# A change to a kernel

A Trainium2 kernel in Tile. Each change is traced through the code before it is run; then its result is given, and at the end why.

## The inputs

The reference program's inputs, by name, type and shape:

~~~text
x: float32 [625, 768]
src: int32 [20625]
dst: int32 [20625]
L0_gnn_W: float32 [768, 768]
L0_gnn_b: float32 [768]
L0_ffn_norm1_w: float32 [768]
L0_ffn_norm3_w: float32 [768]
L0_ffn_gate_w: float32 [8, 768]
L0_ffn_w1: float32 [8, 1024, 768]
L0_ffn_b1: float32 [8, 1024]
L0_ffn_w2: float32 [8, 768, 1024]
L0_ffn_b2: float32 [8, 768]
L0_ffn_w3: float32 [8, 1024, 768]
L0_ffn_b3: float32 [8, 1024]
L0_ffn_fc1_w: float32 [2048, 768]
L0_ffn_fc1_b: float32 [2048]
L0_ffn_fc2_w: float32 [768, 2048]
L0_ffn_fc2_b: float32 [768]
L1_gnn_W_fc: float32 [64, 64]
L1_gnn_attn_l: float32 [12, 64]
L1_gnn_attn_r: float32 [12, 64]
L1_gnn_W_res: float32 [64, 64]
L1_ffn_norm_w: float32 [768]
L1_ffn_router_w: float32 [8, 768]
L1_ffn_gate_w: float32 [8, 1536, 768]
L1_ffn_up_w: float32 [8, 1536, 768]
L1_ffn_down_w: float32 [8, 768, 1536]
~~~

## The kernel

This version passes the check below. Parts that the changes do not touch are left out, as marked.

~~~python
import numpy as np
import concourse.bass as bass
import concourse.tile as tile
from concourse import mybir
from concourse.bass import ds
from concourse.masks import make_identity
F32 = mybir.dt.float32
F16 = mybir.dt.float16
BF16 = mybir.dt.bfloat16
I32 = mybir.dt.int32
U32 = mybir.dt.uint32
AF = mybir.ActivationFunctionType
OP = mybir.AluOpType
AX = mybir.AxisListType
PSUM = bass.MemoryType.PSUM
ENG = mybir.EngineType
P = 128
N = 625
T = 5
NT = T * P
D = 768
C6 = D // P
HF = D // 2
H = 12
DH = 64
NE = 8
EDGES = 20625
ECH = 164
EPN = EDGES // N
WN = 25
NW = N // WN
SLACK = 8
WS = 256.0
IWS = 1.0 / WS
# ... lines 35 to 37 left out
BASES = [sum(CAPS[:r]) for r in range(NE)]
OVF0 = 4096.0
ROWS = NT + P
NF = {"0": 8, "1": 12}
AHEAD = 5
AGB = 4
FAF = 1
LOADS = 6
MAN = 1
GM = 1
S0 = 2
S1 = 3
S2 = 2
# ... lines 51 to 56 stand in the diff
    for r, cap in enumerate(caps):
        out.append([(o, min(P, cap - o)) for o in range(0, cap, P)])
    return out
class Kern:
    def __init__(self, tc, A, caps=None, slack=SLACK):
        self.tc, self.nc, self.A = tc, tc.nc, A
        self.caps = list(caps or CAPS)
        self.bases = [sum(self.caps[:r]) for r in range(NE)]
        self.slots = sum(self.caps)
        self.blocks = blocks_of(self.caps)
        self.block_ids, n = [], 0
        for b in self.blocks:
            self.block_ids.append(list(range(n, n + len(b))))
# ... lines 70 to 72 left out
    def bcast(self, ap, shape, axis):
        for a in sorted(axis if isinstance(axis, (list, tuple)) else [axis]):
            ap = ap.unsqueeze(a)
        return ap.to_broadcast(shape)
    def rsqrt(self, pool, v, n):
        ops, y = self.rsqrt_ops(pool, v, n)
        for f in ops:
            f()
        return y
    def rsqrt_ops(self, pool, v, n, out=None):
        y = pool.tile([P, n], F32, name="rq") if out is None else out
        return [lambda: self.nc.gpsimd.tensor_tensor(y, v, self.half[:, :n], op=OP.pow)], y
    def stats(self, pool, x, mv):
        nc = self.nc
        st = pool.tile([P, 2, 6], F32, name="bn")
        for i in range(2):
            nc.vector.bn_stats(st[:, i, :], x[:, i * HF:(i + 1) * HF])
        nc.vector.bn_aggr(mv, st)
    def split_w(self, st, h, l):
        nc = self.nc
        nc.scalar.activation(h, st, AF.Copy, scale=WS)
        nc.vector.scalar_tensor_tensor(l, st, WS, h, op0=OP.mult, op1=OP.subtract)
    def to_T(self, ps, tag, x, t, th, tl, bufs=2):
        nc = self.nc
        for g in range(2):
            pt = ps.tile([P, 512], F32, name=tag, bufs=bufs)
            for c in range(3):
                k = 3 * g + c
                nc.tensor.transpose(pt[:, c * P:(c + 1) * P], x[:, k * P:(k + 1) * P], self.idf)
            v = pt[:, :3 * P].rearrange("p (c n) -> p c n", c=3)
            hh = th[:, 3 * g:3 * g + 3, t * P:(t + 1) * P]
            nc.scalar.activation(hh, v, AF.Copy)
            nc.vector.tensor_tensor(tl[:, 3 * g:3 * g + 3, t * P:(t + 1) * P], v, hh, op=OP.subtract)
    def row(self, name, i):
        a = self.A["rows"]
        t = self.rows.tile([P, D], F32, name="row")
# ... lines 109 to 115 left out
        self.half = pool.tile([P, 2 * T], F32, name="half")
        nc.gpsimd.memset(self.half, -0.5)
        self.idf = pool.tile([P, P], F32, name="idf")
# ... lines 119 to 133 left out
        self.ones_f = pool.tile([P, P], F32, name="ones_f")
# ... lines 135 to 140 left out
        nc.vector.tensor_scalar(self.dummy, self.pidx, float(NT), None, op0=OP.add)
# ... lines 142 to 153 left out
    def gnn0(self, gb):
        tc, nc, A = self.tc, self.nc, self.A
        X = self.X
        with tc.tile_pool(name="g0", bufs=1, reuse_waits="tile") as g0, \
                tc.tile_pool(name="g0s", bufs=2, reuse_waits="tile") as sm, \
                tc.tile_pool(name="g0p", bufs=2, space=PSUM, reuse_waits="tile") as ps:
# ... lines 160 to 165 left out
                w = self.wst.tile([P, 2 * D], F32, name="wst")
# ... lines 167 to 169 left out
            key = g0.tile([P, ECH], F32, name="key")
            low = g0.tile([P, ECH], F16, name="low")
            q_i = g0.tile([P, 2, ECH], I32, name="q_i")
            xTh = g0.tile([P, C6, NT], F16, name="xTh")
            xTl = g0.tile([P, C6, NT], F16, name="xTl")
# ... lines 175 to 183 left out
            mv = g0.tile([P, T, 2], F32, name="mv")
            ve = g0.tile([P, T], F32, name="ve")
# ... lines 186 to 195 left out
                st["nm"] = nm = sm.tile([P, T], F32, name="nm")
# ... lines 197 to 200 left out
                st["xl", t] = xl = sm.tile([P, D], F32, name="xl")
# ... lines 202 to 204 left out
            def drops(k):
                for _ in range(min(k, len(drip))):
                    drip.pop(0)()
            def flip(t):
                xl = st.pop(("xl", t))
                for g in range(2):
                    st["fp", t, g] = pt = ps.tile([P, 512], F32, name="tp")
                    for c in range(3):
                        k = 3 * g + c
                        nc.tensor.transpose(pt[:, c * P:(c + 1) * P], xl[:, k * P:(k + 1) * P], self.idf)
                    nc.scalar.activation(xTh[:, 3 * g:3 * g + 3, t * P:(t + 1) * P],
                                         pt[:, :3 * P].rearrange("p (c n) -> p c n", c=3), AF.Copy)
# ... lines 217 to 236 left out
            def turn(w, lost=False):
                pt = ps.tile([P, 512], F32, name="tp")
                nc.tensor.transpose(pt[:, :P], Cw[:, w, :], self.idf)
                src = pt[:, :WN * T].rearrange("p (d q) -> p q d", q=T)
                ws = slice(w * WN, (w + 1) * WN)
                nc.scalar.activation(CTh[:, :, ws], src, AF.Copy)
                if lost:
                    nc.vector.tensor_tensor(CTl[:, :, ws], src, CTh[:, :, ws], op=OP.subtract)
# ... lines 245 to 379 left out
    def attention(self, xfT, gather):
        tc, nc, A = self.tc, self.nc, self.A
        X = self.X
        xTh, xTl = xfT
        w1n = self.row("norm1", 1)
        w3n = self.row("norm3", 2)
        with tc.tile_pool(name="at", bufs=1, reuse_waits="tile") as at, \
                tc.tile_pool(name="ats", bufs=2, side="right", reuse_waits="tile") as sm, \
                tc.tile_pool(name="atp", bufs=2, space=PSUM, reuse_waits="tile") as ps:
# ... lines 389 to 395 left out
            def moments(t):
                mv = sm.tile([P, 2], F32, name="mv")
                self.stats(sm, X[:, t, :], mv)
                ve = sm.tile([P, 2], F32, name="ve")
                nc.gpsimd.tensor_scalar(ve[:, 0:1], mv[:, 1:2], 1e-5, None, op0=OP.add)
                nc.gpsimd.tensor_scalar(ve[:, 1:2], mv[:, 1:2], 8.0 * (1.0 + 1e-5), 8.0 * 1e-10,
                                        op0=OP.mult, op1=OP.add)
                sh = self.cp.tile([P, 2, 2], F32, name=f"sh{t}")
                self.rsqrt_ops(sm, ve, 2, sh[:, 1, :])[0][0]()
                nc.gpsimd.tensor_scalar(sh[:, 0, :], sh[:, 1, :], mv[:, 0:1], -1.0, op0=OP.mult, op1=OP.mult)
                shifts.append(sh)
# ... lines 407 to 418 left out
                        pt = ps.tile([P, 4, 2 * P], F16, name="pt", bufs=3)
# ... lines 420 to 442 left out
            def drops(k):
                for _ in range(min(k, len(drip))):
                    drip.pop(0)()
# ... lines 446 to 452 left out
                nm = sm.tile([P, 1], F32, name="nm", bufs=4)
# ... lines 454 to 462 left out
            def flip(i):
                pr = pr3[:, i % 3, :]
                PTh = sm.tile([P, T, P], F16, name="PTh", bufs=3)
                PTl = sm.tile([P, T, P], F16, name="PTl", bufs=3)
                for lo, m in ((0, 3), (3, 2)):
                    drops(1)
                    pt = ps.tile([P, 4, P], F32, name="pt", bufs=3)
                    for j in range(m):
                        nc.tensor.transpose(pt[:, j, :], pr[:, (lo + j) * P:(lo + j + 1) * P], self.idf)
                    nc.scalar.activation(PTh[:, lo:lo + m, :], pt[:, :m, :], AF.Copy)
                    nc.vector.tensor_tensor(PTl[:, lo:lo + m, :], pt[:, :m, :], PTh[:, lo:lo + m, :],
                                            op=OP.subtract)
                st["pt", i] = PTh, PTl
# ... lines 476 to 487 left out
                    rd = sm.tile([P, 4], F32, name="rd", bufs=3)
# ... lines 489 to 513 left out
                junk = sm.tile([P, D], F32, name="junk", bufs=1)
# ... lines 515 to 524 left out
                st["xf", t] = xf = sm.tile([P, D], F32, name="xf")
# ... lines 526 to 533 left out
            def turn(t):
                self.to_T(ps, "pt", st.pop(("xf", t)), t, xTh, xTl, 3)
# ... lines 536 to 554 left out
        xf = sm.tile([P, D], F32, name="xf")
# ... lines 556 to 559 left out
        tc, nc, A = self.tc, self.nc, self.A
        xTh, xTl = xfT
        R = {}
        big = self.rt
        def tl(shape, dt=F32, name="x"):
            return big.tile(shape, dt, name="rt_" + name)
        gst = tl([P, C6, NE], F32, "gst")
        nc.sync.dma_start(gst, A["gate_" + key])
        gw = tl([P, C6, 2, NE], F16, "gw")
# ... lines 569 to 571 left out
        pl = ps.tile([P, T, 2, NE], F32, name="xt", bufs=8 - AGB)
# ... lines 573 to 580 left out
        nc.vector.tensor_reduce(mx, lg, axis=AX.X, op=OP.max)
        nc.vector.tensor_tensor(lg, lg, self.bcast(mx, [P, T, NE], 2), op=OP.subtract)
# ... lines 583 to 585 left out
        nc.vector.tensor_reduce(sm_, pe, axis=AX.X, op=OP.add)
        nc.vector.reciprocal(sm_, sm_)
        nc.vector.tensor_tensor(pe, pe, self.bcast(sm_, [P, T, NE], 2), op=OP.mult)
        top = tl([P, T, NE], F32, "top")
# ... lines 590 to 605 left out
        sel = tl([P, T, NE], F16, "sel")
        nc.vector.tensor_tensor(sel, oh[:, 0], oh[:, 1], op=OP.add)
        pp = ps.tile([P, T + 1, NE], F32, name="xt", bufs=8 - AGB)
# ... lines 609 to 614 left out
        cnt = pos[:, T, :]
# ... lines 616 to 621 left out
        nc.vector.tensor_reduce(rank, cube, axis=AX.X, op=OP.add)
# ... lines 623 to 633 left out
        nc.vector.tensor_reduce(order, cube2, axis=AX.X, op=OP.add)
# ... lines 635 to 639 left out
        nc.vector.tensor_tensor(ov, cnt, capE, op=OP.subtract)
# ... lines 641 to 644 left out
        nc.vector.tensor_reduce(nblk, steps, axis=AX.X, op=OP.add)
        nc.vector.tensor_tensor(cube, self.lt8, self.bcast(nblk, [P, NE, NE], 1), op=OP.mult)
        ovb = tl([P, NE], F32, "ovb")
        nc.vector.tensor_reduce(ovb, cube, axis=AX.X, op=OP.add)
        ovt = tl([P, 1], F32, "ovt")
        nc.vector.tensor_reduce(ovt, nblk, axis=AX.X, op=OP.add)
# ... lines 651 to 654 left out
        nc.vector.tensor_scalar(diff, ovb, float(P), OVF0, op0=OP.mult, op1=OP.add)
# ... lines 656 to 660 left out
        nc.vector.tensor_tensor(ge, ge, self.bcast(diff, [P, T, NE], 1), op=OP.mult)
# ... lines 662 to 686 left out
        pi = ps.tile([P, self.nb, 6], F32, name="xt", bufs=8 - AGB)
# ... lines 688 to 710 left out
        ws = tl([P, nb], F32, "ws" + suf)
# ... lines 712 to 724 left out
        nc, ps = self.nc, self.eps
        xh = self.xp.tile([P, C6, max(self.caps)], F16, name="xh")
        xl = self.xp.tile([P, C6, max(self.caps)], F16, name="xl")
        for ((o, n), b), xg in zip(zip(blocks, ids), xgs):
            for g in range(2):
                pt = ps.tile([P, 3, P], F32, name="xt", bufs=8 - AGB)
# ... lines 731 to 738 left out
        wst, whl = self.wpools[self.wi % len(self.wpools)]
        self.wi += 1
        st = wst.tile([P, 2 * D], F32, name="wst")
        h = whl.tile([P, 2 * D], F16, name="wh")
        l = whl.tile([P, 2 * D], F16, name="wl")
# ... lines 744 to 747 left out
        A, nf = self.A, NF[key]
# ... lines 749 to 769 left out
            self.st_[j] = st = self.wpools[j % len(self.wpools)][0].tile([P, 2 * D], F32, name="wst")
# ... lines 771 to 779 left out
            self.wl_[j] = l = self.wpools[j % len(self.wpools)][1].tile([P, 2 * D], F16, name="wl")
# ... lines 781 to 787 left out
    def stage1(self, key, bt, x, cap, after=None):
        nc, A, ps = self.nc, self.A, self.eps
        xh, xl = x
# ... lines 791 to 832 left out
    def stage2(self, key, h, cap):
        nc, A, ps = self.nc, self.A, self.eps
# ... lines 835 to 837 left out
        for d in range(C6):
            g, wh, wl = self.now()
            py = ps.tile([P, 2, 256], F32, name="ag", bufs=AGB)
            i = 0
            for f in range(nf):
                w = slice(f * P, (f + 1) * P)
                for a, b in ((wh, hh), (wh, hl), (wl, hh)):
                    nc.tensor.matmul(py[:, 0, :cap], a[:, w], b[:, f, :cap], start=i == 0, stop=i == 3 * nf - 1)
                    i += 1
            if bt is None:
                nc.scalar.activation(yT[:, d, :cap], py[:, 0, :cap], AF.Copy, scale=IWS)
            else:
                nc.scalar.activation(yT[:, d, :cap], py[:, 0, :cap], AF.Identity, scale=IWS,
                                     bias=bt[:, 16 + d:17 + d])
            self.hi(g + AHEAD)
            self.lo(g + AHEAD - 1)
        return yT
    def put_y(self, R, suf, yT, blocks, ids):
        nc, ps = self.nc, self.eps
        for (o, n), b in zip(blocks, ids):
            yr = self.ex.tile([P, D], F32, name="yr", bufs=3)
            for g in range(2):
                pt = ps.tile([P, 3, P], F32, name="xt", bufs=8 - AGB)
                for c in range(3):
                    nc.tensor.transpose(pt[:n, c, :], yT[:, 3 * g + c, o:o + n], self.idf)
                nc.scalar.activation(yr[:n, g * HF:(g + 1) * HF], pt[:n, :, :].rearrange("p c n -> p (c n)"),
                                     AF.Copy, scale=R["ws" + suf][:n, b:b + 1])
# ... lines 865 to 871 stand in the diff
                               skip_runtime_bounds_check_because="ranks are a permutation of the experts")
                for r in range(NE)]
        bl, bi = self.blocks, self.block_ids
        msch = tc.manual_schedule()
        if MAN:
            msch.__enter__()
        bt = self.biases(key, regs[ORDER[0]])
        self.begin([c for r in ORDER for c in self.chunks(key, regs[r])])
        r = ORDER[0]
        x = self.x_of(self.gather(R, "", bl[r], bi[r]), bl[r], bi[r])
        yT = None
        for i, r in enumerate(ORDER):
            q = ORDER[i + 1] if i + 1 < NE else None
            gs = self.gather(R, "", bl[q], bi[q]) if q is not None else None
            def put(o=ORDER[i - 1], i=i, yT=yT):
                if i:
                    self.put_y(R, "", yT, bl[o], bi[o])
            h = self.stage1(key, bt, x, self.caps[r], put)
# ... lines 890 to 895 stand in the diff
        if MAN:
            msch.__exit__(None, None, None)
        big = self.rt
        def tl(shape, dt=F32, name="x"):
            return big.tile(shape, dt, name="rt_" + name)
        ctr = tl([P, 1], F32, "ctr")
        nc.vector.memset(ctr, 0.0)
        n_ov = nc.values_load(R["ovt_i"][0:1, 0:1], min_val=0, max_val=24,
                              skip_runtime_bounds_check_because="a count of blocks of tokens")
        with tc.For_i(0, n_ov, 1) as _:
            a = tl([P, NE], F32, "oa")
            nc.vector.tensor_tensor(a, ctr.to_broadcast([P, NE]), R["ovb"], op=OP.is_ge)
            b = tl([P, NE], F32, "ob")
            nc.vector.tensor_tensor(b, R["ovb"], R["nblk"], op=OP.add)
# ... lines 910 to 913 left out
            nc.vector.tensor_reduce(e_f, a, axis=AX.X, op=OP.add)
# ... lines 915 to 927 left out
            pi = self.eps.tile([P, 1, 6], F32, name="xt", bufs=8 - AGB)
# ... lines 929 to 937 left out
    def shared(self, sm, xfT, acc_d):
        tc, nc, A, ps = self.tc, self.nc, self.A, self.eps
        X = self.X
        xTh, xTl = xfT
        with tc.tile_pool(name="sh", bufs=1, reuse_waits="tile") as sh, tc.tile_pool(name="shs", bufs=2) as ss:
# ... lines 943 to 970 left out
                st = self.wst.tile([P, 2 * D], F32, name="wst")
# ... lines 972 to 974 left out
            for t in range(T):
                tb = slice(t * P, (t + 1) * P)
# ... lines 977 to 986 left out
                for g in range(2):
                    hs = slice(g * HF, (g + 1) * HF)
                    nc.vector.scalar_tensor_tensor(xb[:, hs], po[g][:, :HF], IWS, X[:, t, hs],
                                                   op0=OP.mult, op1=OP.add)
                nc.gpsimd.dma_start(acc_d[tb, :], xb)
    def layer0(self, stop):
        tc, nc = self.tc, self.nc
        acc_d = tc.dram_tile([ROWS, D], F32, name="acc_d")
        self.xf_d = tc.dram_tile([NT, D], F32, name="xf0_d")
        with tc.tile_pool(name="xfT", bufs=1, side="right", reuse_waits="tile") as xp:
            xTh = xp.tile([P, C6, NT], F16, name="xTh")
            xTl = xp.tile([P, C6, NT], F16, name="xTl")
            with tc.tile_pool(name="g0b", bufs=1, side="right", reuse_waits="tile") as gb:
                gather = self.gnn0(gb)
                nc.gpsimd.dma_start(self.C_d[N:, :], self.zz[:NT - N, :NT])
                nc.gpsimd.dma_start(acc_d[NT:, :], self.zz)
                if stop == "gnn0":
                    with tc.tile_pool(name="gp", bufs=2, space=PSUM) as ps:
                        for t in range(T):
                            gather(t, ps.tile([P, 2, 512], F32, name="s"))
# ... lines 1007 to 1026 stand in the diff
    def dump_tok(self, name, X):
# ... lines 1028 to 1236 stand in the diff
        with tc.tile_pool(name="xfT1", bufs=1, reuse_waits="tile") as xp:
# ... lines 1238 to 1243 stand in the diff
                    tc.tile_pool(name="ps1", bufs=2, space=PSUM, reuse_waits="tile") as self.eps, \
                    tc.tile_pool(name="wst1", bufs=3, reuse_waits="tile") as ws, \
                    tc.tile_pool(name="whl1", bufs=6, reuse_waits="tile") as wl:
                R = self.route("1", None, (xTh, xTl), self.eps)
                self.wpools = [(self.wst, wl), (ws, wl)]
                self.experts("1", R, A["out"])
    def body(self, stop=None):
        tc, nc = self.tc, self.nc
        with tc.tile_pool(name="const", bufs=1, reuse_waits="tile") as cp, \
                tc.tile_pool(name="rows", bufs=2, reuse_waits="tile") as self.rows, \
                tc.tile_pool(name="wst", bufs=3, reuse_waits="tile") as self.wst:
            self.wi, self.cp = 0, cp
            self.consts(cp)
            self.X = cp.tile([P, T, D], F32, name="X")
            self.C_d = tc.dram_tile([NT, NT], F32, name="C_d")
            self.zz = cp.tile([P, D], F32, name="zz")
            nc.gpsimd.memset(self.zz, 0.0)
            self.layer0(stop)
            self.dump_tok("x2", self.X)
# ... lines 1263 to 1282 left out
    for key, a, b, d in (("0", "L0_ffn_w1", "L0_ffn_w3", "L0_ffn_w2"),
                         ("1", "L1_ffn_gate_w", "L1_ffn_up_w", "L1_ffn_down_w")):
# ... lines 1285 to 1303 left out
    A = {n: nc.dram_tensor(n, a.shape, mybir.dt.from_np(a.dtype), kind="ExternalInput").ap()
         for n, a in arrays.items()}
# ... lines 1306 to 1310 left out
~~~

## The check

Each version is built for the chip and then run in the instruction-level simulator with its race detector on. The run must end, and the outputs must be finite and agree with the reference within bounds. A version can fail by a data race, a semaphore race, a deadlock, NaN or inf, wrong values, a read of memory that it has not written, or a refusal by the build. The simulator fills memory that was never written with NaN and refuses most reads of bytes that still belong to an earlier tile. Tile gives a tile its slot at its first write; tiles of one tag take their slots in the order in which the code first writes them, while other ready work may be reordered; a deadlock over slots is found when the kernel is built.

## Change 1, to the kernel above

~~~diff
--- before.py
+++ after.py
@@ -51,6 +51,11 @@
 S3 = 1
 S4 = 6
 S5 = 20
+GA = 2
+GB = 1
+GC = 3
+GS = 2
+GF = (3, 4, 6, 5)
 ORDER = [0, 6, 1, 5, 2, 4, 3, 7]
 def blocks_of(caps):
     out = []
@@ -865,7 +870,7 @@
             nc.gpsimd.indirect_dma_start(
                 out=self.acc_d, out_offset=bass.IndirectOffsetOnAxis(ap=R["si" + suf][:n, b:b + 1], axis=0),
                 in_=yr[:n, :], in_offset=None, compute_op=OP.add)
-    def experts(self, key, R, acc_d):
+    def experts(self, key, R, acc_d, between=None):
         tc, nc, A = self.tc, self.nc, self.A
         self.acc_d = acc_d
         regs = [nc.values_load(R["order_i"][0:1, r:r + 1], engines=[ENG.SP], min_val=0, max_val=NE - 1,
@@ -890,6 +895,8 @@
             if q is not None:
                 bt = self.biases(key, regs[q])
                 x = self.x_of(gs, bl[q], bi[q])
+            if between is not None:
+                between(i)
             yT = self.stage2(key, h, self.caps[r])
         r = ORDER[-1]
         self.put_y(R, "", yT, bl[r], bi[r])
@@ -1007,20 +1014,31 @@
                     self.dump_tok("x1", self.X)
                     return
                 self.attention((xTh, xTl), gather)
-            with tc.tile_pool(name="whl", bufs=3, reuse_waits="tile") as whl, \
-                    tc.tile_pool(name="rt0", bufs=1, reuse_waits="tile") as self.rt, \
-                    tc.tile_pool(name="xp0", bufs=2, reuse_waits="tile") as self.xp, \
-                    tc.tile_pool(name="ps0", bufs=2, space=PSUM, reuse_waits="tile") as self.eps:
-                self.wpools = [(self.wst, whl)]
-                R = self.route("0", None, (xTh, xTl), self.eps)
-                self.shared(None, (xTh, xTl), acc_d)
-                with tc.tile_pool(name="ex0", bufs=2, reuse_waits="tile") as self.ex, \
-                        tc.tile_pool(name="wst0", bufs=3, reuse_waits="tile") as ws, \
-                        tc.tile_pool(name="whl0", bufs=3, reuse_waits="tile") as wl:
-                    self.wpools.append((ws, wl))
-                    self.experts("0", R, acc_d)
+            whl_, rt_, xp_, ps_ = (tc.tile_pool(name="whl", bufs=3, reuse_waits="tile"),
+                                   tc.tile_pool(name="rt0", bufs=1, reuse_waits="tile"),
+                                   tc.tile_pool(name="xp0", bufs=2, reuse_waits="tile"),
+                                   tc.tile_pool(name="ps0", bufs=2, space=PSUM, reuse_waits="tile"))
+            whl, self.rt, self.xp, self.eps = (p.__enter__() for p in (whl_, rt_, xp_, ps_))
+            self.wpools = [(self.wst, whl)]
+            R = self.route("0", None, (xTh, xTl), self.eps)
+            self.gnn1_weights(self.eps)
+            self.shared(None, (xTh, xTl), acc_d)
+        self.cpool = tc.tile_pool(name="cnt", bufs=1, side="right", reuse_waits="tile")
+        self.held(self.cpool.__enter__())
+        def between(i):
+            if i == 1:
+                self.counts()
+            if 2 <= i < T + 2:
+                self.absent(i - 2)
+        with tc.tile_pool(name="ex0", bufs=2, reuse_waits="tile") as self.ex, \
+                tc.tile_pool(name="wst0", bufs=3, reuse_waits="tile") as ws, \
+                tc.tile_pool(name="whl0", bufs=3, reuse_waits="tile") as wl:
+            self.wpools.append((ws, wl))
+            self.experts("0", R, acc_d, between)
         for t in range(T):
             nc.sync.dma_start(self.X[:, t, :], acc_d[t * P:(t + 1) * P, :])
+        for p in (ps_, xp_, rt_, whl_):
+            p.__exit__(None, None, None)
     def dump(self, name, src):
         if name in self.A:
             self.nc.sync.dma_start(self.A[name], src)
@@ -1028,209 +1046,284 @@
         if name in self.A:
             for t in range(T):
                 self.nc.sync.dma_start(self.A[name][t * P:(t + 1) * P, :], X[:, t, :])
+    def gnn1_weights(self, ps):
+        tc, nc, A, cp = self.tc, self.nc, self.A, self.cp
+        self.BF = [cp.tile([P, 2 * P], F16, name=f"BF{j}") for j in range(2)]
+        self.BA = [cp.tile([P, C6, 2, 2], F16, name=f"BA{j}") for j in range(2)]
+        with tc.tile_pool(name="gw", bufs=1, reuse_waits="tile") as gw:
+            wf = gw.tile([DH, 2, DH], F32, name="wf")
+            att = gw.tile([DH, 2 * H], F32, name="att")
+            wt = gw.tile([P, 2, DH], F32, name="wt")
+            for i in range(2):
+                nc.sync.dma_start(wf[:, i, :], A["wfc"])
+                nc.sync.dma_start(wt[i * DH:(i + 1) * DH, :, :], A["wt"])
+            nc.sync.dma_start(att, A["attn"])
+            bf = gw.tile([P, 2, 2, DH], F32, name="bf")
+            ba = gw.tile([P, C6, 2, 2], F32, name="ba")
+            nc.vector.memset(bf, 0.0)
+            nc.vector.memset(ba, 0.0)
+            pw = ps.tile([P, T, 2, NE], F32, name="xt", bufs=8 - AGB).rearrange("p t a e -> p (t a e)")[:, :2 * H]
+            nc.tensor.matmul(pw, wf.rearrange("p i d -> p (i d)"), att, start=True, stop=True)
+            for i in range(2):
+                rows = slice(i * DH, (i + 1) * DH)
+                nc.vector.tensor_copy(bf[rows, :, i, :], wt[rows])
+                nc.vector.tensor_copy(ba[rows, :, :, i],
+                                      pw[rows].rearrange("p (w c i) -> p c w i", w=2, i=2)[:, :, :, i])
+            for (h, l), w in ((self.BF, bf.rearrange("p w i d -> p (w i d)")), (self.BA, ba)):
+                nc.vector.tensor_scalar(h, w, WS, None, op0=OP.mult)
+                nc.vector.scalar_tensor_tensor(l, w, WS, h, op0=OP.mult, op1=OP.subtract)
+    def held(self, pool):
+        nc = self.nc
+        self.C = pool.tile([P, T, NT], F32, name="C")
+        self.MK = pool.tile([P, T, NT], BF16, name="MK")
+        self.RW = [pool.tile([P, C6, P], F16, name=f"RW{j}") for j in range(2)]
+    def counts(self):
+        nc = self.nc
+        nc.sync.dma_start(self.C, self.C_d.rearrange("(t p) n -> p t n", p=P))
+        for r, b in zip(self.RW, self.BA):
+            for i in range(2):
+                rows = slice(i * DH, (i + 1) * DH)
+                nc.gpsimd.tensor_copy(r[rows], self.bcast(b[rows, :, 0, i], [DH, C6, P], 2))
+    def absent(self, t):
+        self.nc.vector.tensor_scalar(self.MK[:, t, :], self.C[:, t, :], 0.0, -1e30, op0=OP.is_equal, op1=OP.mult)
     def gnn1(self, xfT):
         tc, nc, A = self.tc, self.nc, self.A
-        X = self.X
+        X, C, MK = self.X, self.C, self.MK
         oTh, oTl = xfT
         wn = self.row("norm", 4)
         with tc.tile_pool(name="g1", bufs=1, reuse_waits="tile") as g1, \
+                tc.tile_pool(name="g1s", bufs=2, reuse_waits="tile") as gt, \
                 tc.tile_pool(name="g1p", bufs=2, space=PSUM, reuse_waits="tile") as ps:
-            C = g1.tile([P, T, NT], F32, name="C")
-            nc.sync.dma_start(C, self.C_d.rearrange("(t p) n -> p t n", p=P))
-            MK = g1.tile([P, T, NT], BF16, name="MK")
             FTP = g1.tile([P, T, H * (DH + 1) + P], F32, name="FTP")
             RES = g1.tile([P, T, D], F32, name="RES")
+            AR = g1.tile([P, H, NT], F32, name="AR")
+            xTh = g1.tile([P, C6, NT], F16, name="xTh")
+            xTl = g1.tile([P, C6, NT], F16, name="xTl")
             a12 = g1.tile([P, T, 2, H], F32, name="a12")
-            a1T = g1.tile([H, NT], F32, name="a1T")
+            p2 = g1.tile([P, T, H], F32, name="p2")
+            amax = g1.tile([P, T, H], F32, name="amax")
+            kk = g1.tile([P, T, H], F32, name="kk")
+            bi = g1.tile([P, T, H], F32, name="bi")
+            ek = g1.tile([P, T, H], F32, name="ek")
             mv = g1.tile([P, T, 2], F32, name="mv")
-            nc.gpsimd.memset(FTP[:, :, H * (DH + 1):], 0.0)
+            st, later, drip = {}, {}, []
+            units = [(t, h) for t in range(T) for h in range(H)]
+            n = len(units)
             def fv(t):
                 return FTP[:, t, :H * (DH + 1)].rearrange("p (h d) -> p h d", h=H)
-            with tc.tile_pool(name="g1w", bufs=1, reuse_waits="tile") as gw, tc.tile_pool(name="g1s", bufs=2) as sm:
-                BD = gw.tile([P, C6, 260], F32, name="BD")
-                wf = gw.tile([DH, 2, DH], F32, name="wf")
-                att = gw.tile([DH, 2 * H], F32, name="att")
-                wt = gw.tile([P, 2, DH], F32, name="wt")
-                nc.gpsimd.memset(BD, 0.0)
-                for i in range(2):
-                    nc.sync.dma_start(wf[:, i, :], A["wfc"])
-                    nc.sync.dma_start(wt[i * DH:(i + 1) * DH, :, :], A["wt"])
-                nc.sync.dma_start(att, A["attn"])
-                pw = ps.tile([P, 512], F32, name="pt")
-                nc.tensor.matmul(pw[:, :2 * H], wf.rearrange("p i d -> p (i d)"), att, start=True, stop=True)
-                for i in range(2):
-                    rows = slice(i * DH, (i + 1) * DH)
-                    for w in range(2):
-                        nc.vector.tensor_copy(BD[rows, :, w * P + i * DH:w * P + (i + 1) * DH],
-                                              self.bcast(wt[rows, w, :], [DH, C6, DH], 1))
-                        nc.vector.tensor_copy(BD[rows, :, 256 + 2 * w + i],
-                                              pw[rows, w * H:(w + 1) * H].rearrange("p (c i) -> p c i", i=2)[:, :, i])
-                Bh = gw.tile([P, C6, 260], F16, name="Bh")
-                Bl = gw.tile([P, C6, 260], F16, name="Bl")
-                nc.scalar.activation(Bh, BD, AF.Copy, scale=WS)
-                nc.vector.scalar_tensor_tensor(Bl, BD, WS, Bh, op0=OP.mult, op1=OP.subtract)
-                nc.vector.tensor_scalar(MK, C, 0.0, -1e30, op0=OP.is_equal, op1=OP.mult)
-                xTh = gw.tile([P, C6, NT], F16, name="xTh")
-                xTl = gw.tile([P, C6, NT], F16, name="xTl")
+            def pair():
+                return ps.tile([P, 1024], F32, name="pt", bufs=3)
+            def single():
+                return ps.tile([P, 4, P], F32, name="pa", bufs=2)
+            def drops(k):
+                for _ in range(min(k, len(drip))):
+                    drip.pop(0)()
+            def moments(t):
+                self.stats(gt, X[:, t, :], mv[:, t, :])
+                ve = gt.tile([P, 1], F32, name="ve")
+                nc.gpsimd.tensor_scalar(ve, mv[:, t, 1:2], 1e-5, None, op0=OP.add)
+                ops, r = self.rsqrt_ops(gt, ve, 1)
+                ops[0]()
+                nm = gt.tile([P, 1], F32, name="nm")
+                nc.gpsimd.tensor_scalar(nm, r, mv[:, t, 0:1], -1.0, op0=OP.mult, op1=OP.mult)
+                st["r", t] = r, nm
+            def norm(t):
+                r, nm = st.pop(("r", t))
+                xl = gt.tile([P, D], F32, name="xl")
+                nc.scalar.activation(xl, X[:, t, :], AF.Identity, scale=r, bias=nm)
+                st["xl", t] = xl
+            def turn(x, t, th, tl):
+                pt = pair()
+                for c in range(C6):
+                    o = (c // 3) * 512 + (c % 3) * P
+                    nc.tensor.transpose(pt[:, o:o + P], x[:, c * P:(c + 1) * P], self.idf)
+                tb = slice(t * P, (t + 1) * P)
+                for g in range(2):
+                    v = pt[:, g * 512:g * 512 + 3 * P].rearrange("p (c n) -> p c n", c=3)
+                    nc.scalar.activation(th[:, 3 * g:3 * g + 3, tb], v, AF.Copy)
+                    nc.vector.tensor_tensor(tl[:, 3 * g:3 * g + 3, tb], v, th[:, 3 * g:3 * g + 3, tb], op=OP.subtract)
+            def logits(t):
+                tb = slice(t * P, (t + 1) * P)
+                pl = single()[:, 0, :4 * C6].rearrange("p (c n) -> p c n", c=C6)
+                bh, bl = (b.rearrange("p c w i -> p c (w i)") for b in self.BA)
+                for c in range(C6):
+                    for i, (a, b) in enumerate(((xTh, bh), (xTh, bl), (xTl, bh))):
+                        nc.tensor.matmul(pl[:, c, :], a[:, c, tb], b[:, c, :], start=i == 0, stop=i == 2)
+                nc.vector.tensor_scalar(a12[:, t].rearrange("p w (c i) -> p c w i", i=2),
+                                        pl.rearrange("p c (w i) -> p c w i", w=2), IWS, None, op0=OP.mult)
+            def top():
+                pt = pair()
                 for t in range(T):
-                    self.stats(sm, X[:, t, :], mv[:, t, :])
-                ve = g1.tile([P, T], F32, name="ve")
-                nc.vector.tensor_scalar(ve, mv[:, :, 1], 1e-5, None, op0=OP.add)
-                r = self.rsqrt(g1, ve, T)
-                def norm(t):
-                    xl = sm.tile([P, D], F32, name="xl")
-                    nc.vector.tensor_scalar(xl, X[:, t, :], mv[:, t, 0:1], r[:, t:t + 1],
-                                            op0=OP.subtract, op1=OP.mult)
-                    self.to_T(ps, "pt", xl, t, xTh, xTl)
-                def feats(t):
-                    tb = slice(t * P, (t + 1) * P)
-                    for c in range(C6):
-                        pf = ps.tile([P, 512], F32, name="pf")
-                        for i, (a, b) in enumerate(((xTh, Bh), (xTh, Bl), (xTl, Bh))):
-                            nc.tensor.matmul(pf[:, :260], a[:, c, tb], b[:, c, :], start=i == 0, stop=i == 2)
-                        nc.scalar.activation(fv(t)[:, 2 * c:2 * c + 2, :DH],
-                                             pf[:, :P].rearrange("p (h d) -> p h d", h=2), AF.Copy, scale=IWS)
-                        nc.scalar.activation(RES[:, t, c * P:(c + 1) * P], pf[:, P:2 * P], AF.Copy, scale=IWS)
-                        nc.vector.tensor_scalar(a12[:, t, :, 2 * c:2 * c + 2],
-                                                pf[:, 256:260].rearrange("p (w i) -> p w i", w=2), IWS, None,
-                                                op0=OP.mult)
-                for t in range(T + 1):
-                    if t < T:
-                        norm(t)
-                    if t:
-                        feats(t - 1)
-            with tc.tile_pool(name="g1b", bufs=1, reuse_waits="tile") as gb, tc.tile_pool(name="g1t", bufs=2) as gt:
-                for g in range(2):
-                    pt = ps.tile([P, 512], F32, name="pt")
-                    ts = (0, 1, 2) if g == 0 else (3, 4)
-                    for j, t in enumerate(ts):
-                        nc.tensor.transpose(pt[:H, j * P:(j + 1) * P], a12[:, t, 0, :], self.idf)
-                    nc.vector.tensor_copy(a1T[:, ts[0] * P:(ts[-1] + 1) * P], pt[:H, :len(ts) * P])
-                amx = gb.tile([H, 1], F32, name="amx")
-                nc.vector.tensor_reduce(amx, a1T, axis=AX.X, op=OP.max)
-                sel = gb.tile([H, H, P], F32, name="sel")
-                nc.gpsimd.tensor_copy(sel, self.bcast(self.idf[:H, :H], [H, H, P], 2))
-                am = gb.tile([H, H], F32, name="am")
+                    nc.tensor.transpose(pt[:H, t * P:(t + 1) * P], a12[:, t, 0, :], self.idf)
+                amx = g1.tile([H, 1], F32, name="amx")
+                nc.vector.tensor_reduce(amx, pt[:H, :NT], axis=AX.X, op=OP.max)
+                am = g1.tile([H, H], F32, name="am")
                 nc.vector.tensor_scalar(am, self.idf[:H, :H], amx, None, op0=OP.mult)
-                pm = ps.tile([P, 512], F32, name="pt")
-                nc.tensor.matmul(pm[:, :H], self.ones_f[:H, :], am, start=True, stop=True)
-                amb = gb.tile([P, H], F32, name="amb")
-                nc.vector.tensor_copy(amb, pm[:, :H])
-                p2 = gb.tile([P, T, H], F32, name="p2")
-                nc.vector.tensor_tensor(p2, a12[:, :, 0, :], self.bcast(amb, [P, T, H], 1), op=OP.subtract)
+                pm = single()[:, 0, :H]
+                nc.tensor.matmul(pm, self.ones_f[:H, :], am, start=True, stop=True)
+                nc.vector.tensor_tensor(p2, a12[:, :, 0, :], self.bcast(pm, [P, T, H], 1), op=OP.subtract)
                 nc.scalar.activation(p2, p2, AF.Exp, scale=0.2)
-                AR = gb.tile([P, H, NT], F32, name="AR")
-                amax = gb.tile([P, T, H], F32, name="amax")
-                kk = gb.tile([P, T, H], F32, name="kk")
-                bi = gb.tile([P, T, H], F32, name="bi")
-                ek = gb.tile([P, T, H], F32, name="ek")
-                half = NT // 2
-                def spread(h):
-                    for g in range(2):
-                        pt = ps.tile([P, 512], F32, name="pt")
-                        nc.tensor.matmul(pt[:, :half], sel[:, h, :], a1T[:, g * half:(g + 1) * half],
-                                         start=True, stop=True)
-                        nc.scalar.activation(AR[:, h, g * half:(g + 1) * half], pt[:, :half], AF.Copy)
-                def segmax(t, h):
-                    junk = gt.tile([P, NT], BF16, name="junk")
-                    nc.vector.tensor_tensor_reduce(junk, AR[:, h, :], MK[:, t, :], 1.0, -3e38, op0=OP.add,
-                                                   op1=OP.max, accum_out=amax[:, t, h:h + 1])
-                def guards(t):
-                    nc.vector.tensor_tensor(kk[:, t, :], amax[:, t, :], a12[:, t, 1, :], op=OP.add)
-                    nc.vector.tensor_scalar(kk[:, t, :], kk[:, t, :], 0.0, 0.8, op0=OP.max, op1=OP.mult)
-                    nc.vector.scalar_tensor_tensor(bi[:, t, :], a12[:, t, 1, :], 0.8, kk[:, t, :],
-                                                   op0=OP.mult, op1=OP.subtract)
-                    nc.scalar.activation(ek[:, t, :], kk[:, t, :], AF.Exp, scale=-1.0)
-                units = [(t, h) for t in range(T) for h in range(H)]
-                st = {}
-                def weigh(i):
-                    t, h = units[i]
-                    ex = gt.tile([P, NT], F32, name="ex")
-                    nc.scalar.activation(ex, AR[:, h, :], AF.Exp, scale=0.8, bias=bi[:, t, h:h + 1])
-                    st["ex", i] = ex
-                def mask(i):
-                    t, h = units[i]
-                    ex = st.pop(("ex", i))
-                    em = gt.tile([P, NT], F32, name="em", bufs=3)
-                    nc.vector.scalar_tensor_tensor(em, ex, ek[:, t, h:h + 1], C[:, t, :], op0=OP.max, op1=OP.mult)
-                    st["em", i] = em
-                def flip(i):
-                    em = st.pop(("em", i))
-                    eT = gt.tile([P, T, P], F32, name="eT", bufs=3)
-                    for lo, m in ((0, 3), (3, 2)):
-                        pt = ps.tile([P, 512], F32, name="pt")
-                        for j in range(m):
-                            nc.tensor.transpose(pt[:, j * P:(j + 1) * P], em[:, (lo + j) * P:(lo + j + 1) * P],
-                                                self.idf)
-                        nc.scalar.activation(eT[:, lo:lo + m, :].rearrange("p s n -> p (s n)"), pt[:, :m * P],
-                                             AF.Copy)
-                    st["eT", i] = eT
-                def mix(i):
-                    t, h = units[i]
-                    eT = st.pop(("eT", i))
-                    if h % 4 == 0:
-                        st["pa"] = ps.tile([P, 4, P], F32, name="pa")
-                    pa = st["pa"]
-                    o = h * (DH + 1)
-                    for k in range(T):
-                        nc.tensor.matmul(pa[:, h % 4, :], eT[:, k, :], FTP[:, k, o:o + P],
-                                         start=k == 0, stop=k == T - 1)
-                    if h % 4 == 3:
-                        rd = gt.tile([P, 4], F32, name="rd")
-                        nc.vector.tensor_scalar(rd, pa[:, :, DH], 1e-37, None, op0=OP.max)
-                        nc.vector.reciprocal(rd, rd)
-                        for g in range(4):
-                            hs = slice((h - 3 + g) * DH, (h - 2 + g) * DH)
-                            nc.vector.scalar_tensor_tensor(RES[:, t, hs], pa[:, g, :DH], rd[:, g:g + 1],
-                                                           RES[:, t, hs], op0=OP.mult, op1=OP.add)
-                def close(t):
-                    x = X[:, t, :]
-                    nc.vector.scalar_tensor_tensor(x, RES[:, t, :], 0.0, x, op0=OP.max, op1=OP.add)
-                    self.stats(gt, x, mv[:, t, :])
-                    ve = gt.tile([P, 2], F32, name="ve")
-                    v = mv[:, t, 1:2]
-                    nc.vector.tensor_scalar(ve[:, 0:1], v, 1e-5, None, op0=OP.add)
-                    nc.vector.tensor_scalar(ve[:, 1:2], v, 1.0 + 1e-6, 1e-11, op0=OP.mult, op1=OP.add)
-                    r = self.rsqrt(gt, ve, 2)
-                    xf = RES[:, t, :]
-                    nc.vector.tensor_scalar(xf, x, mv[:, t, 0:1], r[:, 1:2], op0=OP.subtract, op1=OP.mult)
-                    nc.vector.tensor_tensor(xf, xf, wn, op=OP.mult)
-                    nc.gpsimd.dma_start(self.xf_d[t * P:(t + 1) * P, :], xf)
-                    nm = gt.tile([P, 2], F32, name="nm")
-                    nc.vector.tensor_scalar(nm[:, 0:1], r[:, 0:1], 1.0, None, op0=OP.add)
-                    nc.vector.tensor_tensor(nm[:, 1:2], mv[:, t, 0:1], r[:, 0:1], op=OP.mult)
-                    nc.vector.tensor_scalar(x, x, nm[:, 0:1], nm[:, 1:2], op0=OP.mult, op1=OP.subtract)
-                    nc.gpsimd.dma_start(A["out"][t * P:(t + 1) * P, :], x)
-                for h in range(H):
-                    spread(h)
-                    segmax(0, h)
-                guards(0)
-                for t in range(T):
-                    nc.vector.tensor_tensor(fv(t)[:, :, :DH], fv(t)[:, :, :DH],
-                                            self.bcast(p2[:, t, :], [P, H, DH], 2), op=OP.mult)
-                    nc.vector.tensor_copy(fv(t)[:, :, DH], p2[:, t, :])
-                n = len(units)
-                for i in range(n + 7):
-                    if i < n:
-                        t, h = units[i]
-                        weigh(i)
-                    if 0 <= i - 1 < n:
-                        mask(i - 1)
-                    if i < n:
-                        if t + 1 < T:
-                            segmax(t + 1, h)
-                            if h == H - 1:
-                                guards(t + 1)
-                    if 0 <= i - 2 < n:
-                        flip(i - 2)
-                    if 0 <= i - 3 < n:
-                        mix(i - 3)
-                        if units[i - 3][1] == H - 1:
-                            close(units[i - 3][0])
-                    j = i - 7
-                    if j >= 0 and units[j][1] == H - 1:
-                        t = units[j][0]
-                        self.to_T(ps, "pt", RES[:, t, :], t, oTh, oTl)
+            def spread(t):
+                tb = slice(t * P, (t + 1) * P)
+                for g in range(3):
+                    if g % 2 == 0:
+                        pt = pair()
+                    v = pt[:, g % 2 * 512:(g % 2 + 1) * 512].rearrange("p (h n) -> p h n", h=4)
+                    for j in range(4):
+                        h = 4 * g + j
+                        rows = slice(h % 2 * DH, (h % 2 + 1) * DH)
+                        for i, (w, x) in enumerate(((0, xTh), (0, xTl), (1, xTh))):
+                            nc.tensor.matmul(v[:, j, :], self.RW[w][rows, h // 2, :], x[rows, h // 2, tb],
+                                             start=i == 0, stop=i == 2)
+                    dst = AR[:, 4 * g:4 * g + 4, tb]
+                    if g < GS:
+                        nc.scalar.activation(dst, v, AF.Copy, scale=IWS)
+                    else:
+                        nc.vector.tensor_scalar(dst, v, IWS, None, op0=OP.mult)
+            def feats(t):
+                tb = slice(t * P, (t + 1) * P)
+                for c0, m in ((0, 4), (4, 2)):
+                    if m == 4:
+                        pf = pair().rearrange("p (c n) -> p c n", c=4)
+                    else:
+                        pf = single().rearrange("p c n -> p (c n)").rearrange("p (c n) -> p c n", c=2)
+                    for c in range(m):
+                        for i, (a, b) in enumerate(((xTh, 0), (xTh, 1), (xTl, 0))):
+                            nc.tensor.matmul(pf[:, c, :], a[:, c0 + c, tb], self.BF[b], start=i == 0, stop=i == 2)
+                    hs = slice(2 * c0, 2 * c0 + 2 * m)
+                    nc.scalar.activation(RES[:, t, c0 * P:(c0 + m) * P].rearrange("p (c n) -> p c n", c=m),
+                                         pf[:, :, P:], AF.Copy, scale=IWS)
+                    if m == 4:
+                        nc.vector.tensor_tensor(fv(t)[:, hs, :DH].rearrange("p (c i) d -> p c i d", i=2),
+                                                pf[:, :, :P].rearrange("p c (i d) -> p c i d", i=2),
+                                                self.bcast(p2[:, t, hs].rearrange("p (c i) -> p c i", i=2),
+                                                           [P, m, 2, DH], 3), op=OP.mult)
+                    else:
+                        for j in range(2 * m):
+                            h = 2 * c0 + j
+                            nc.scalar.activation(fv(t)[:, h, :DH], pf[:, j // 2, j % 2 * DH:(j % 2 + 1) * DH], AF.Copy,
+                                                 scale=p2[:, t, h:h + 1])
+            def segmax(i):
+                t, h = units[i]
+                junk = gt.tile([P, NT], BF16, name="junk")
+                nc.vector.tensor_tensor_reduce(junk, AR[:, h, :], MK[:, t, :], 1.0, -3e38, op0=OP.add,
+                                               op1=OP.max, accum_out=amax[:, t, h:h + 1])
+            def guards(t):
+                k = kk[:, t, :]
+                nc.vector.tensor_tensor(k, amax[:, t, :], a12[:, t, 1, :], op=OP.add)
+                nc.vector.tensor_scalar(k, k, 0.0, 0.8, op0=OP.max, op1=OP.mult)
+                nc.vector.scalar_tensor_tensor(bi[:, t, :], a12[:, t, 1, :], 0.8, k, op0=OP.mult, op1=OP.subtract)
+                nc.scalar.activation(ek[:, t, :], k, AF.Exp, scale=-1.0)
+            def weigh(i):
+                t, h = units[i]
+                st["ex", i] = ex = gt.tile([P, NT], F32, name="ex", bufs=3)
+                nc.scalar.activation(ex, AR[:, h, :], AF.Exp, scale=0.8, bias=bi[:, t, h:h + 1])
+            def mask(i):
+                t, h = units[i]
+                st["em", i] = em = gt.tile([P, NT], F32, name="em", bufs=3)
+                nc.vector.scalar_tensor_tensor(em, st.pop(("ex", i)), ek[:, t, h:h + 1], C[:, t, :],
+                                               op0=OP.max, op1=OP.mult)
+            def flip(i):
+                em = st.pop(("em", i))
+                st["eT", i] = eT = gt.tile([P, T, P], F32, name="eT", bufs=3)
+                pt = pair()
+                for j in range(T):
+                    nc.tensor.transpose(pt[:, j * P:(j + 1) * P], em[:, j * P:(j + 1) * P], self.idf)
+                nc.scalar.activation(eT.rearrange("p s n -> p (s n)"), pt[:, :NT], AF.Copy)
+            def mix(i):
+                t, h = units[i]
+                eT = st.pop(("eT", i))
+                if h % 4 == 0:
+                    st["pa"] = single()
+                pa = st["pa"]
+                o = h * (DH + 1)
+                for k in range(T):
+                    nc.tensor.matmul(pa[:, h % 4, :], eT[:, k, :], FTP[:, k, o:o + P], start=k == 0, stop=k == T - 1)
+                if h % 4 == 3:
+                    rd = gt.tile([P, 4], F32, name="rd", bufs=3)
+                    def add(g):
+                        hs = slice((h - 3 + g) * DH, (h - 2 + g) * DH)
+                        return lambda: nc.vector.scalar_tensor_tensor(RES[:, t, hs], pa[:, g, :DH], rd[:, g:g + 1],
+                                                                      RES[:, t, hs], op0=OP.mult, op1=OP.add)
+                    drip.append(lambda: nc.vector.tensor_scalar(rd, pa[:, :, DH], 1e-37, None, op0=OP.max))
+                    drip.append(lambda: nc.vector.reciprocal(rd, rd))
+                    drip.extend(add(g) for g in range(4))
+            def close(t):
+                x = X[:, t, :]
+                nc.vector.scalar_tensor_tensor(x, RES[:, t, :], 0.0, x, op0=OP.max, op1=OP.add)
+                self.stats(gt, x, mv[:, t, :])
+                ve = gt.tile([P, 2], F32, name="ve2")
+                v = mv[:, t, 1:2]
+                nc.gpsimd.tensor_scalar(ve[:, 0:1], v, 1e-5, None, op0=OP.add)
+                nc.gpsimd.tensor_scalar(ve[:, 1:2], v, 1.0 + 1e-6, 1e-11, op0=OP.mult, op1=OP.add)
+                ops, r = self.rsqrt_ops(gt, ve, 2)
+                ops[0]()
+                nm = gt.tile([P, 3], F32, name="nm3")
+                nc.gpsimd.tensor_scalar(nm[:, 0:2], r, mv[:, t, 0:1], -1.0, op0=OP.mult, op1=OP.mult)
+                nc.gpsimd.tensor_scalar(nm[:, 2:3], r[:, 0:1], 1.0, None, op0=OP.add)
+                st["cl", t] = r, nm
+            def tokens(t):
+                r, nm = st["cl", t]
+                xf = RES[:, t, :]
+                nc.scalar.activation(xf, X[:, t, :], AF.Identity, scale=r[:, 1:2], bias=nm[:, 1:2])
+                eng = nc.gpsimd if t < T - 1 else nc.vector
+                eng.tensor_tensor(xf, xf, wn, op=OP.mult)
+                nc.gpsimd.dma_start(self.xf_d[t * P:(t + 1) * P, :], xf)
+            def base(t):
+                r, nm = st.pop(("cl", t))
+                x = X[:, t, :]
+                nc.scalar.activation(x, x, AF.Identity, scale=nm[:, 2:3], bias=nm[:, 0:1])
+                nc.gpsimd.dma_start(A["out"][t * P:(t + 1) * P, :], x)
+            msch = tc.manual_schedule()
+            msch.__enter__()
+            nc.gpsimd.memset(FTP[:, :, H * (DH + 1):], 0.0)
+            warm = gt.tile([P, 1], F32, name="warm")
+            nc.scalar.activation(warm, self.half[:, 0:1], AF.Exp)
+            for i in range(T + GC):
+                if i < T:
+                    moments(i)
+                if 0 <= i - GB < T:
+                    norm(i - GB)
+                if 0 <= i - GB - 1 < T:
+                    turn(st.pop(("xl", i - GB - 1)), i - GB - 1, xTh, xTl)
+                if 0 <= i - GC < T:
+                    logits(i - GC)
+                    spread(i - GC)
+            top()
+            nc.vector.tensor_scalar(FTP[:, :, :H * (DH + 1)].rearrange("p t (h d) -> p t h d", h=H)[:, :, :, DH], p2, WS,
+                                    None, op0=OP.mult)
+            for h in range(H):
+                segmax(h)
+                if h % 2 and h // 2 < T:
+                    feats(h // 2)
+            guards(0)
+            for s in range(GA):
+                segmax(H + s)
+            for s in range(n + 3):
+                if s < n:
+                    weigh(s)
+                if 0 <= s - 1 < n:
+                    mask(s - 1)
+                if 0 <= s - 2 < n:
+                    flip(s - 2)
+                i = s + H + GA
+                if s < n and i < n:
+                    segmax(i)
+                    if units[i][1] == H - 1:
+                        guards(units[i][0])
+                drops(2)
+                if 0 <= s - 3 < n:
+                    mix(s - 3)
+                    t, h = units[s - 3]
+                    if h == H - 1:
+                        far = GF if t < T - 1 else (0, 0, 0, 0)
+                        for d, f in zip(far, (close, tokens, lambda t: turn(RES[:, t, :], t, oTh, oTl), base)):
+                            later.setdefault(s + d, []).append((f, t))
+                for f, t in later.pop(s, ()):
+                    drops(len(drip))
+                    f(t)
+            assert not later and not drip
+            msch.__exit__(None, None, None)
     def layer1(self):
         tc, nc, A = self.tc, self.nc, self.A
         self.xf_d = tc.dram_tile([NT, D], F32, name="xf1_d")
@@ -1238,6 +1331,7 @@
             xTh = xp.tile([P, C6, NT], F16, name="xTh")
             xTl = xp.tile([P, C6, NT], F16, name="xTl")
             self.gnn1((xTh, xTl))
+            self.cpool.__exit__(None, None, None)
             with tc.tile_pool(name="rt1", bufs=1, reuse_waits="tile") as self.rt, \
                     tc.tile_pool(name="ex1", bufs=2, reuse_waits="tile") as self.ex, \
                     tc.tile_pool(name="xp1", bufs=2, reuse_waits="tile") as self.xp, \
~~~

### Trace

1. Hunks in order.
- Constants GA=2, GB=1, GC=3, GS=2, GF=(3,4,6,5).
- `experts` takes `between` and calls `between(i)` before `stage2`, inside the manual schedule.
- `layer0`: pools whl, rt0, xp0, ps0 are entered by hand and left after the X reload. `gnn1_weights` runs after `route`. Right-side pool `cnt` opens after xfT closes.
- `gnn1_weights`: BF and BA in the const pool, pool gw, one "xt" PSUM tile.
- `held`, `counts`, `absent`: C, MK and RW[2] in cnt.
- `gnn1`: PSUM tags "pt" (pairs) and "pa" (singles), new SBUF tiles in g1 and g1s, a manual schedule with drip and later lists.
- `layer1`: closes cnt after `gnn1`.

2. Weights: does the packing agree with the old BD? `pw` is 24 columns of an 80-column tile, and the matmul is [64,128] against [64,24]. `"p (w c i) -> p c w i"` gives c=6, so column w*12+2c+i lands in `ba[rows, c, w, i]`, which is the old `256 + 2 * w + i`. `bf` is (w i d), the old `w * P + i * DH`. Both are zeroed by `nc.vector.memset` before the half-filled copies, so no unwritten byte is read. The vector copies keep input and output on the same start partition. This closes.

3. Writers of C, MK and RW. `between(1)` runs `counts`; `between(2..6)` runs `absent(0..4)`. The ORDER loop runs i=0..7, so all five MK slices and both RW halves are written. RW gets `b[rows, :, 0, i]` for i=0 on partitions 0-63 and i=1 on 64-127. C_d is complete from layer 0 and tracked. All bytes exist before `gnn1`.

4. Pools. Closing xfT and opening cnt happens on the right side, while whl, rt0, xp0 and ps0 are on the left. The hand exits run ps_, xp_, rt_, whl_, the reverse of entry. `cpool` leaves after g1 has closed. Growth in layer 0 is cnt's 12800+6400+3072 = 22272 bytes in place of xfT's 15360; the const and rt totals are left out, so the sum cannot be formed.

5. PSUM in `gnn1`. A pair of 1024 fp32 is 4096 bytes, two banks, three buffers: six banks. A single of 4*128 fp32 is one bank, two buffers: two. The total is eight, and ps0 has closed. The transposes in `flip` place j=0..3 in bank 0 and j=4 in bank 1, so no output crosses a bank.

6. First loop. At i=0 moments(0). At i=1 moments(1), norm(0). At i=2 moments(2), norm(1), turn(0). At i=3 turn(1), then logits(0), spread(0). At i=7 logits(4), spread(4). The two "rq" slots: moments(2) reuses moments(0)'s, whose reader norm(0) was issued at i=1. The two "xl" slots: norm(2), at i=3, reuses norm(0)'s, whose reader turn(0) was issued at i=2. No slot wait points forward.

7. `spread`, operand values. For head h, the stationary is `self.RW[w][rows, h // 2, :]` with `rows = slice(h % 2 * DH, (h % 2 + 1) * DH)`, 64 partitions by 128 identical columns; the moving operand is `x[rows, h // 2, tb]`. Every output row becomes the a1 logit of head h. The three terms hi*hi, lo*hi and hi*lo match the old split. The value is right if each write lands alone.

8. `spread`, the banks. With g=0, `v = pt[:, 0:512]` viewed as [P,4,128] is exactly one bank. j=0 is head 0, rows 0-63, row tile at 0, three matmuls into columns 0-127. j=1 is head 1, rows 64-127, row tile at 64, columns 128-255 of the same bank. j=2 goes back to row 0, and j=3 to row 64. With g=1 the same happens in the pair's second bank, with g=2 in the next pair. All outputs span partitions 0-127, so every quadrant is shared.

9. Is anything between the j=0 and j=1 writes that orders them? Both are TensorE instructions, with no other engine's instruction between them; the evacuation comes only after j=3. Tile gives two TensorE instructions queue order only. The Trainium skill on TensorE says that matmuls in different row groups run concurrently in the array, starting about 4 ns apart, so program order does not separate their writes. The skill on PSUM says that different row tiles may not access one bank at the same time, that software must synchronise them, and that on the chip this raised the collision error at four or more fp32 columns. Here each matmul writes 128 columns. Start flags do not help: they order nothing. This remains open as a bank conflict, met at spread(0), in each g and t.

10. Does other new code do likewise? `logits`, `feats` and `mix` contract over all 128 partitions, so one row tile. `pw` uses K=64 only at partition 0. In `top`, `am` starts at partition 0 with a single matmul. The place is `spread` alone. The old `spread` contracted over `sel[:, h, :]` from partition 0 only, so it never alternated. Whether the attention code alternates row tiles within a bank lies in left-out lines.

11. Main loop. At s=0: weigh(0), segmax(14), drops. segmax 0-11 and 12-13 ran earlier, so coverage is continuous; i=59 comes at s=45. guards(1) runs when i=23, at s=9, ahead of weigh(12). mix starts at s=3. At s=6 head 3 appends six drips, drained two each at s=7, 8, 9. The next "pa" allocation that reuses that slot is at head 8, s=11, after the drain, so two singles suffice.

12. Closing. For t=0, the head 11 mix is at s=14; close at 17 after three drains, tokens at 18, base at 19, turn at 20. tokens reads X before base overwrites it, and `st["cl", t]` is popped last by base. For t=3, s=50 and the last entry is 56. For t=4, s=62 with zeros: entries are added before `later.pop(62)`, `drops(len(drip))` empties the list, and the order is close, tokens, turn, base. The assertion holds.

13. Scaling and shapes. FTP's ones column is `p2 * WS`, and the features come from PSUM without IWS, so both carry 256 and the ratio cancels. For h=11, o=715 and o+128=843, inside 908; the 128 tail is set to zero. feats(0..4) run at h=1,3,5,7,9, before mix. GpSimd touches no PSUM operand in the new lines. Values look sound.

14. Weighing. Data flow, slots, banks in number and tile lifetimes close. What stands is step 9: consecutive matmuls from row tiles 0 and 64 into one bank, across all quadrants, ordered only by issue. It appears on every schedule and before any output is formed. The forecast is a PSUM bank conflict, reported as a race; the remaining doubt is whether the detector distinguishes row tiles on one engine.

Verdict before the run: it fails with a data race (chance of passing: 42 in 100).

### Result

The version failed with a data race.

~~~text
PsumBankConflict: PSUM bank conflict (core 0): PE WRITE(pt_12337) and the earlier PE WRITE(pt_12337) both use PSUM bank 2, partitions 0-31, and nothing orders them: the earlier instruction is PE instruction #13847 and engine PE is only synchronized with PE instructions through #13799. PSUM collision: two Tensor Engine matmuls from different row tiles (stationary operands at SBUF partitions 0 and 64, tiling mode 64x128) write the same PSUM bank quadrant (partitions 0-127 and 0-127) without ordering. The PE array runs different row tiles of one tiling mode concurrently; on trn2 this is NRT error 1004 (PSUM_COLLISION) at 4 or more fp32 columns per matmul and silently wrong sums at 1-2 columns.
Prior Instruction I-12340 :  PE Matmult out=[dt.float32@pt_12337_set:[[1024, 128], [1, 128]]] in=[dt.float16@xTh_12235_set:[[3840, 64], [1, 128]], dt.float16@RW1_6272_set:[[768, 64], [1, 128]]] start_tensor_calc=False stop_tensor_calc=True tile_size=(64, 128) tile_position=(0, 0) ldweights=False 
Current Instruction I-12341 :  PE Matmult out=[dt.float32@pt_12337_set+128:[[1024, 128], [1, 128]]] in=[dt.float16@xTh_12235_set+245760:[[3840, 64], [1, 128]], dt.float16@RW0_6271_set+49152:[[768, 64], [1, 128]]] start_tensor_calc=True stop_tensor_calc=False tile_size=(64, 128) tile_position=(64, 0) ldweights=False 
~~~

## Trying a fix

Step 9 of the trace found this fault. I-12340 is the last matmul of head 0 (row tile 0, `RW1`); I-12341 is the first of head 1 (row tile 64, `RW0`, output +128). Both write bank 2. Each bank must hold heads of one parity; zero-padded weights would cost SBUF.

~~~diff
--- before.py
+++ after.py
@@ -1166,19 +1166,19 @@
             def spread(t):
                 tb = slice(t * P, (t + 1) * P)
-                for g in range(3):
-                    if g % 2 == 0:
-                        pt = pair()
-                    v = pt[:, g % 2 * 512:(g % 2 + 1) * 512].rearrange("p (h n) -> p h n", h=4)
-                    for j in range(4):
-                        h = 4 * g + j
-                        rows = slice(h % 2 * DH, (h % 2 + 1) * DH)
-                        for i, (w, x) in enumerate(((0, xTh), (0, xTl), (1, xTh))):
-                            nc.tensor.matmul(v[:, j, :], self.RW[w][rows, h // 2, :], x[rows, h // 2, tb],
-                                             start=i == 0, stop=i == 2)
-                    dst = AR[:, 4 * g:4 * g + 4, tb]
-                    if g < GS:
-                        nc.scalar.activation(dst, v, AF.Copy, scale=IWS)
-                    else:
-                        nc.vector.tensor_scalar(dst, v, IWS, None, op0=OP.mult)
+                halves = AR.rearrange("p (c i) n -> p i c n", i=2)
+                for g, (c0, m) in enumerate(((0, 4), (4, 2))):
+                    pt = pair()
+                    for k in range(2):
+                        v = pt[:, k * 512:k * 512 + m * P].rearrange("p (c n) -> p c n", c=m)
+                        rows = slice(k * DH, (k + 1) * DH)
+                        for j in range(m):
+                            for i, (w, x) in enumerate(((0, xTh), (0, xTl), (1, xTh))):
+                                nc.tensor.matmul(v[:, j, :], self.RW[w][rows, c0 + j, :], x[rows, c0 + j, tb],
+                                                 start=i == 0, stop=i == 2)
+                        dst = halves[:, k, c0:c0 + m, tb]
+                        if 2 * g + k < GS:
+                            nc.scalar.activation(dst, v, AF.Copy, scale=IWS)
+                        else:
+                            nc.vector.tensor_scalar(dst, v, IWS, None, op0=OP.mult)
             def feats(t):
                 tb = slice(t * P, (t + 1) * P)
~~~

In each pair of `spread`, the first bank now takes only even heads from row tile 0 and the second only odd heads from row tile 64, so no bank mixes row tiles. All twelve heads are written, still with two pairs per token block and no new SBUF. Evacuations rise from three to four, through a strided view of `AR`. The remaining risk is a later fault in `gnn1`, which the simulator had not reached; steps 11 to 13 make it small. Chance of passing: 82 in 100.

The patched version passed the check.

The run confirms the cause: with each bank fed from one row tile, the conflict is gone and no second fault showed; the patched version was not run on a chip. The patch cures the fault, adds no wait between the row tiles, and still allows row tiles 0 and 64 to overlap across the pair's two banks. It costs a fourth evacuation per token block. "Each bank must hold heads of one parity" is too strong: zero-padded weights, named in the same sentence, also avoid it, and so would synchronization between the row tiles.

## Why change 1 failed

The rule that decides, from the message and from the Trainium skill on PSUM: different row tiles of one tiling mode may not write one bank and quadrant without synchronization. Queue order on TensorE is not enough. The old `spread` was safe because `sel[:, h, :]` and `a1T` both start at partition 0, so one row tile wrote each bank.

The fault is one of the chip as well: 128 fp32 columns per matmul is above the four from which the skill reports error 1004. This kernel on a chip is not run.

The trace in hindsight. The forecast of a failure was right, though it left a chance of 42 in 100 of passing. Steps 8 and 9 decide the case and hold, and the message names the predicted place, spread(0), j=0 against j=1.

The result settles step 14's doubt: the detector does distinguish row tiles on one engine. Step 3's statement that C_d is complete, step 4's unformed space total and step 10's remark on attention rest on left-out lines. Step 4's growth is also incomplete: it leaves out `BF` and `BA`, which `gnn1_weights` adds to the const pool. The trace named no second fault, and the run of the patched version showed none.

To carry over. When a change splits a matmul's contraction over different partition ranges, check the start partition of the stationary operand for each pair of matmuls that write the same PSUM bank and quadrant: different row tiles of one tiling mode need separate banks or quadrants, one common row tile instead (as with zero-padded weights), or synchronization that PE issue order does not give.
